# A change to a kernel

A Trainium2 kernel in Tile for eight cores. Each change is traced through the code before it is run; then its result is given, and at the end why.

## The inputs

From the reference program:

~~~python
kernel_name = 'mk_adaln_ffn_d1_seqx_r4_6548fc'
~~~

The reference program's inputs, by name, type and shape, before any split over the cores:

~~~text
x: bfloat16 [2, 1024, 256]
cond_512: bfloat16 [2, 128]
L0_cond_W_dec: bfloat16 [128, 7710]
L0_cond_b_dec: bfloat16 [7710]
L0_cond_V: bfloat16 [30, 256]
L0_ffn_gate_w: bfloat16 [8, 256]
L0_ffn_lb_bias: bfloat16 [8]
L0_ffn_w1: bfloat16 [8, 256, 256]
L0_ffn_w2: bfloat16 [8, 256, 256]
L0_ffn_cfc: bfloat16 [256, 256]
L0_ffn_cproj: bfloat16 [256, 256]
~~~

## The kernel

This version passes the check below.

~~~python
from concourse import bass, mybir
from concourse.kernels.custom_comms.operand import DstId, remote_transfer
from concourse.libnrt import PhysicalAddress, get_dma_mask_from_physical, logical_to_physical_core_id
F32 = mybir.dt.float32
BF = mybir.dt.bfloat16
ALU = mybir.AluOpType
ACTF = mybir.ActivationFunctionType
ENG = mybir.EngineType
N_CORES = 8
ALL = ("core_a", "core_b", "hbm")
def input_shard_spec():
    return {
        "x": ("core_a", ("core_b", "hbm"), None),
        "L0_ffn_w1": (ALL, None, None),
        "L0_ffn_w2": (ALL, None, None),
        "L0_ffn_cfc": (ALL, None),
        "L0_ffn_cproj": (ALL, None),
    }
def _phys(arm, rank):
    return logical_to_physical_core_id(arm.logical - arm.logical % N_CORES + rank, arm.node_id_4 & 1, trn_type="TRN2")
def _engines(arm, src, dst):
    return get_dma_mask_from_physical(_phys(arm, src), _phys(arm, dst))
def _routes(arm, ranks, per):
    me, taken, found = arm.pa.phys, 0, {}
    todo = [(bin(get_dma_mask_from_physical(me, _phys(arm, d))).count("1"), d) for d in ranks]
    for _, d in sorted(todo):
        ph = _phys(arm, d)
        free = get_dma_mask_from_physical(me, ph) & ~taken
        mask = sum(1 << e for e in [e for e in range(16) if free >> e & 1][:per])
        taken |= mask
        pa = PhysicalAddress.from_phys(ph)
        found[d] = (DstId(rid=pa.rid, pnc=pa.pnc), mask)
    return found
def kernel(tc, ins, outs):
    nc = tc.nc
    x, cond, W, bdec, V = ins["x"], ins["cond_512"], ins["L0_cond_W_dec"], ins["L0_cond_b_dec"], ins["L0_cond_V"]
    gw, lb, w1, w2 = ins["L0_ffn_gate_w"], ins["L0_ffn_lb_bias"], ins["L0_ffn_w1"], ins["L0_ffn_w2"]
    cfc, cproj = ins["L0_ffn_cfc"], ins["L0_ffn_cproj"]
    out = outs[0]
    with tc.sbuf_pool(name="sb", bufs=1) as sb, tc.psum_pool(name="ps", bufs=1) as ps:
        def T(shape, name, dt=BF):
            return sb.tile(shape, dt, name=name)
        def P(shape, name, tag, dt=F32):
            return ps.tile(shape, dt, name=name, tag=tag)
        mm, tp = nc.tensor.matmul, nc.tensor.transpose
        vcopy, acopy = nc.vector.tensor_copy, nc.scalar.copy
        Ud = T([128, 2, 32], "Ud", F32)
        Ad = T([128, 2, 256], "Ad")
        Ash = T([32, 256], "Ash")
        wd0 = T([128, 8, 256], "wd0")
        wd1 = T([128, 8, 256], "wd1")
        cpd = T([128, 8, 64], "cpd")
        og = T([128, 2, 8, 256], "og")
        Wt = T([128, 960], "Wt")
        muT = T([128, 2], "muT")
        mown = T([128, 1], "mown")
        V_ = T([30, 256], "V_")
        gwn = T([8, 256], "gwn")
        w1n = T([128, 2, 256], "w1n")
        w2n = T([128, 2, 256], "w2n")
        cpn = T([32, 256], "cpn")
        xn = T([128, 2, 256], "xn")
        cfn = T([32, 256], "cfn")
        Wl = T([128, 32], "Wl")
        bdl = T([128, 32], "bdl")
        bd = T([128, 2, 32], "bd")
        Ut = T([128, 2, 32], "Ut", F32)
        lb17 = T([128, 17], "lb17")
        one = T([128, 1], "one")
        ident = T([128, 128], "ident")
        dz = T([128, 512], "dz")
        Uf = T([128, 8, 32], "Uf", F32)
        Uh = T([128, 2, 32], "Uh")
        Ul = T([128, 2, 32], "Ul")
        e30 = T([128, 32], "e30")
        VT = T([128, 2, 40], "VT")
        sg = T([128, 2, 9], "sg", F32)
        pe = T([128, 2, 8], "pe", F32)
        rd = T([128, 2, 1], "rd", F32)
        with tc.manual_schedule(engines={ENG.SP, ENG.Activation, ENG.Pool, ENG.DVE}):
            nc.vector.memset(dz[:], 0.0)
            nc.vector.memset(ident[:], 0.0)
            nc.vector.memset(bd[:], 0.0)
            nc.vector.memset(Wl[:], 0.0)
            nc.vector.memset(bdl[:], 0.0)
            nc.vector.memset(bdl[0:1, 30:31], 1.0)
            nc.scalar.preload_act_table_set("natural_log_exp_and_others")
            for arm in tc.SwitchCoreId([ENG.SP]):
                r = arm.logical % N_CORES
                nc.sync.dma_start(out=Wt[:], in_=W[:, r * 960:(r + 1) * 960])
            nc.scalar.dma_start(out=muT[:], in_=cond.rearrange("b m -> m b"))
            nc.sync.dma_start(out=xn[:], in_=x[0].rearrange("(t p) d -> p t d", p=128))
            nc.scalar.dma_start(out=V_[:], in_=V[:, :])
            nc.sync.dma_start(out=w2n[:], in_=w2[0].rearrange("(t p) h -> p t h", p=128))
            nc.sync.dma_start(out=w1n[:], in_=w1[0].rearrange("(t p) d -> p t d", p=128))
            for arm in tc.SwitchCoreId([ENG.SP]):
                b = arm.logical % N_CORES // 4
                nc.sync.dma_start(out=mown[:], in_=cond[b:b + 1, :].rearrange("b m -> m b"))
            nc.sync.dma_start(out=cfn[:], in_=cfc[:, :])
            nc.vector.memset(lb17[:], 0.0)
            nc.vector.memset(lb17[0:1, 16:17], 1e30)
            nc.sync.dma_start(out=lb17[0:1, 8:16], in_=lb[:].unsqueeze(0))
            nc.sync.dma_start(out=cpn[:], in_=cproj[:, :])
            nc.gpsimd.dma_start(out=gwn[:], in_=gw[:, :])
            nc.gpsimd.affine_select(out=ident[:], in_=ident[:], pattern=[[-1, 128]], compare_op=ALU.not_equal, fill=1.0, base=0, channel_multiplier=1)
            nc.gpsimd.dma_start(out=bd[:, :, 0:30], in_=bdec[0:7680].rearrange("(p t k) -> p t k", p=128, t=2))
            nc.gpsimd.dma_start(out=Wl[:, 0:30], in_=W[:, 7680:7710])
            nc.gpsimd.dma_start(out=bdl[0:1, 0:30], in_=bdec[7680:7710].unsqueeze(0))
            nc.vector.memset(Uf[:], 0.0)
            nc.vector.memset(e30[:], 0.0)
            nc.vector.memset(e30[0:1, 30:31], 1.0)
            nc.vector.memset(one[:], 1.0)
            nc.vector.memset(VT[:], 0.0)
            nc.vector.memset(sg[:], 1e-6)
        ob = T([128, 2, 256], "ob")
        w1T = T([128, 2, 256], "w1T")
        cT = T([128, 2, 64], "cT")
        As = T([32, 256], "As")
        Ss = T([32, 32], "Ss")
        ws0 = T([128, 256], "ws0")
        ws1 = T([128, 256], "ws1")
        xT = T([128, 2, 256], "xT")
        GT = T([32, 17], "GT", F32)
        z = T([128, 256], "z", F32)
        zb = T([32, 256], "zb")
        top = T([128, 2, 8], "top", F32)
        wt = T([128, 2, 10], "wt", F32)
        lw = T([128, 2, 10], "lw", F32)
        cap = T([128, 2, 9], "cap", F32)
        dg = T([128, 2, 128], "dg")
        sx = T([128, 2, 8, 32], "sx")
        zs = T([128, 2, 256], "zs")
        rsh = T([128, 2, 256], "rsh")
        hsh = T([128, 2, 256], "hsh")
        mu32 = T([128, 2, 16], "mu32")
        with tc.manual_schedule(engines={ENG.PE, ENG.DVE, ENG.Activation, ENG.Pool}):
            serial = iter(range(99))
            def dummy(n, tag, cols=256):
                pd = P([128, 512], f"pd{next(serial)}", tag)
                for _ in range(n):
                    mm(pd[:, 0:cols], lhsT=dz[:, 0:128], rhs=dz[:, 0:cols], start=True, stop=True)
            def turned(dst, src, b):
                for a in range(2):
                    mm(dst[:, a * 128:(a + 1) * 128], lhsT=src[:, a, b], rhs=ident[:], start=True, stop=True)
            halves = slice(0, 128), slice(128, 256)
            dummy(12, "po1")
            vcopy(mu32[:], muT[:].unsqueeze(2).to_broadcast([128, 2, 16]))
            psU = [P([128, 120], f"psU{half}", ("m0", "m1")[half]) for half in range(2)]
            for half, copy in enumerate((vcopy, acopy)):
                for j in range(4):
                    mm(psU[half][32 * j:32 * j + 32], lhsT=mu32[:].rearrange("m b c -> m (b c)"), rhs=Wt[:, 240 * j + 120 * half:240 * j + 120 * half + 120], start=True, stop=True, tile_position=(0, 32 * j))
                copy(Uf[:, 4 * half:4 * half + 4, 0:30], psU[half][:].rearrange("p (i k) -> p i k", k=30))
            for t, copy in enumerate((vcopy, acopy)):
                px = P([128, 256], f"px{t}", ("h0", "h1")[t])
                for a in range(2):
                    mm(px[:, halves[a]], lhsT=xn[:, a, t::2], rhs=ident[:], start=True, stop=True)
                copy(xT[:, t], px[:])
            p20 = P([128, 256], "pw20", "h2")
            turned(p20, w2n, halves[0])
            acopy(ws0[:], p20[:])
            psV = P([128, 2, 40], "psV", "m0", BF)
            for t in range(2):
                tp(psV[:, t, 0:30], V_[:, halves[t]], ident[0:30, 0:30])
                tp(psV[:, t, 32:40], gwn[:, halves[t]], ident[0:8, 0:8])
            vcopy(VT[:, :, 0:30], psV[:, :, 0:30])
            vcopy(VT[:, :, 32:40], psV[:, :, 32:40])
            pw1 = [P([128, 256], f"pw1{b}", ("h3", "h0")[b]) for b in range(2)]
            for b in range(2):
                turned(pw1[b], w1n, halves[b])
                acopy(w1T[:, b], pw1[b][:])
            with tc.collective(replica_groups=[list(range(8))], shared_outs=[Ud[:], Ad[:], Ash[:], wd0[:], wd1[:], cpd[:]], sems=10) as cc:
                i0 = cc.remote_dma_broadcast_einops(
                    Ud[:], Uf[0::4],
                    remote_sem=cc.sems[0], rearrange="R (j s) (p t) k -> s (R j p) t k", sizes={"t": 2, "j": 4})
                cc.wait_inc(cc.sems[0], i0, acquire=[Ud[:]])
                i2 = []
                i2.append(cc.remote_dma_broadcast_einops(wd0[:], ws0[:], remote_sem=cc.sems[5], local_sem=cc.sems[7], repeat="R p f -> S p R f"))
                nc.vector.tensor_tensor(out=Uh[:], in0=Ud[:], in1=bd[:], op=ALU.add)
                nc.gpsimd.tensor_tensor(out=Ut[:], in0=Ud[:], in1=bd[:], op=ALU.add)
                nc.vector.tensor_tensor(out=Ul[:], in0=Ut[:], in1=Uh[:], op=ALU.subtract)
                psZ = [P([128, 128], f"psZ{n}", ("m1", "po0")[n]) for n in range(2)]
                def zpart(u, rhs, **how):
                    for n in range(2):
                        for j in range(4):
                            mm(psZ[n][32 * j:32 * j + 32], lhsT=u, rhs=rhs(n), start=how.get("start", False), stop=how.get("stop", False), tile_position=(0, 32 * j))
                for t in range(2):
                    zpart(Uh[:, t], lambda n: xT[:, t, halves[n]], start=(t == 0))
                zpart(Wl[:], lambda n: mown[:].to_broadcast([128, 128]))
                zpart(bdl[:], lambda n: one[:].to_broadcast([128, 128]))
                for t in range(2):
                    zpart(Ul[:, t], lambda n: xT[:, t, halves[n]], stop=(t == 1))
                vcopy(z[:, 0:128], psZ[0][:])
                psG = P([32, 17], "psG", "m0")
                mm(psG[:], lhsT=e30[:], rhs=lb17[:], start=True, stop=False, skip_group_check=True)
                for t in range(2):
                    mm(psG[:, 0:16], lhsT=VT[:, t, 0:32], rhs=VT[:, t, 32:40].unsqueeze(1).to_broadcast([128, 2, 8]), start=False, stop=(t == 1), skip_group_check=True)
                acopy(GT[:], psG[:])
                acopy(z[:, 128:256], psZ[1][:])
                psA = P([32, 256], "psA", "po1")
                for t in range(2):
                    mm(psA[:], lhsT=VT[:, t, 0:32], rhs=w1T[:, t, :], start=(t == 0), stop=(t == 1))
                acopy(As[:], psA[:])
                p21 = P([128, 256], "pw21", "h0")
                turned(p21, w2n, halves[1])
                vcopy(ws1[:], p21[:])
                psL = [P([128, 17], f"psL{t}", ("h1", "h2")[t]) for t in range(2)]
                for t in range(2):
                    mm(psL[t][:], lhsT=z[0:32, t * 128:(t + 1) * 128], rhs=GT[:], start=True, stop=True)
                    nc.scalar.activation(out=pe[:, t, 0:8], in_=psL[t][:, 0:8], func=ACTF.Exp, scale=-1.0)
                pc = P([128, 2, 2, 32], "pc", "m1")
                for i, own in enumerate((cfn, cpn)):
                    for b in range(2):
                        mm(pc[:, i, b, :], lhsT=own[:, halves[b]], rhs=ident[0:32, 0:32], start=True, stop=True)
                acopy(cT[:], pc[:].rearrange("p i b c -> p i (b c)"))
                po = [P([128, 256], f"po{t}", f"po{t}") for t in range(2)]
                def residual(t):
                    mm(po[t][:], lhsT=ident[:], rhs=xn[:, t, :], start=True, stop=False, skip_group_check=True)
                residual(0)
                residual(1)
                dummy(3, "h3")
                psS = P([32, 32], "psS", "h0")
                for t in range(2):
                    mm(psS[:], lhsT=VT[:, t, 0:32], rhs=cT[:, 0, 32 * t:32 * t + 32], start=(t == 0), stop=(t == 1))
                dummy(5, "h3")
                vts, vstt, vrec = nc.vector.tensor_scalar, nc.vector.scalar_tensor_tensor, nc.vector.reciprocal
                chain = [
                    lambda t: nc.vector.max(out=top[:, t, :], in_=psL[t][:, 8:16]),
                    lambda t: vts(out=cap[:, t, :], in0=psL[t][:, 8:17], scalar1=top[:, t, 1:2], scalar2=1e-30, op0=ALU.is_ge, op1=ALU.max),
                    lambda t: vts(out=pe[:, t, 0:8], in0=pe[:, t, 0:8], scalar1=1e30, scalar2=1.0, op0=ALU.min, op1=ALU.add),
                    lambda t: vrec(out=sg[:, t, 0:8], in_=pe[:, t, 0:8]),
                    lambda t: vstt(out=wt[:, t, 0:9], in0=sg[:, t, :], scalar=1.0, in1=cap[:, t, :], op0=ALU.mult, op1=ALU.min, accum_out=wt[:, t, 9:10]),
                ]
                for i, t in ((2, 0), (0, 0), (3, 0), (1, 0), (2, 1), (0, 1), (4, 0), (3, 1), (1, 1), (4, 1)):
                    chain[i](t)
                experts = slice(0, 4), slice(4, 8)
                def root(t, g):
                    nc.scalar.activation(out=sx[:, t, experts[g], :], in_=lw[:, t, experts[g]].unsqueeze(2).to_broadcast([128, 4, 32]), func=ACTF.Exp, scale=0.5)
                def diagonal(t):
                    vts(out=dg[:, t, :], in0=ident[:], scalar1=rd[:, t, :], scalar2=None, op0=ALU.mult)
                for t in range(2):
                    nc.scalar.activation(out=lw[:, t, :], in_=wt[:, t, :], func=ACTF.Ln)
                    if t == 0:
                        acopy(Ss[:], psS[:])
                    nc.scalar.activation(out=rd[:, t, :], in_=lw[:, t, 9:10], func=ACTF.Exp, scale=-0.5)
                    for g in range(2):
                        root(t, g)
                    if t == 0:
                        diagonal(0)
                for arm in tc.SwitchCoreId([ENG.Pool]):
                    r = arm.logical % N_CORES
                    cc.remote_dma_fused([
                        remote_transfer(dst_ids=[to], dma_engine_mask=mask, remote_sem=cc.sems[1].sem, src=As[:], dst=Ad[32 * (r % 4):32 * (r % 4) + 32, r // 4, :])
                        for to, mask in _routes(arm, range(N_CORES), 2).values()], local_sem=cc.sems[2])
                i2.append(cc.remote_dma_broadcast_einops(wd1[:], ws1[:], remote_sem=cc.sems[6], local_sem=cc.sems[4], repeat="R p f -> S p R f"))
                i3 = cc.remote_dma_broadcast_einops(Ash[:].rearrange("p (r f) -> p r f", r=8), Ss[:], remote_sem=cc.sems[3], local_sem=cc.sems[8], repeat="R p f -> S p R f")
                i4 = cc.remote_dma_broadcast_einops(cpd[:], cT[:, 1], remote_sem=cc.sems[9], repeat="R p f -> S p R f")
                nc.gpsimd.tensor_copy(zb[:], z[0:32, :])
                cc.wait_inc(cc.sems[1], 16, acquire=[Ad[:]])
                cc.wait_inc(cc.sems[3], i3, acquire=[Ash[:]])
                cc.wait_inc(cc.sems[5], i2[0], acquire=[wd0[:]])
                cc.wait_inc(cc.sems[6], i2[1], acquire=[wd1[:]])
                cc.wait_inc(cc.sems[9], i4, acquire=[cpd[:]])
                cc.wait_inc(cc.sems[8], 16, acquire_for_writing=[Ss[:]])
                cc.wait_inc(cc.sems[2], 16, acquire_for_writing=[As[:]])
                cc.wait_inc(cc.sems[4], 16, acquire_for_writing=[ws1[:]])
                cc.wait_inc(cc.sems[7], 16, acquire_for_writing=[ws0[:]])
            def weight(t, gs, tag):
                psB = P([128, len(gs), 128], f"psB{t}{gs[0]}", tag)
                for i, g in enumerate(gs):
                    mm(psB[:, i, :], lhsT=sx[:, t, experts[g], :].rearrange("p j k -> p (j k)"), rhs=dg[:, t, :], start=True, stop=True)
                return psB
            def scale(t, gs, psB):
                nc.vector.tensor_tensor(out=zs[:, gs[0]:gs[0] + len(gs), halves[t]], in0=psB[:], in1=z[:, halves[t]].unsqueeze(1).to_broadcast([128, len(gs), 128]), op=ALU.mult)
            rr, hd = T([128, 2, 4, 2, 2, 128], "rr"), T([128, 2, 4, 2, 2, 128], "hd")
            def layer1(t, gs, tags):
                ph = [P([128, len(gs), 2, 128], f"ph{t}{gs[0]}{j}", tags[j]) for j in range(4)]
                for i, g in enumerate(gs):
                    for h in range(2):
                        for j in range(4):
                            mm(ph[j][:, i, h, :], lhsT=Ad[32 * j:32 * j + 32, g, halves[h]], rhs=zs[32 * j:32 * j + 32, g, halves[t]], start=True, stop=True)
                return [(rr[:, t, j, gs[0]:gs[0] + len(gs)], ph[j], hd[:, t, j, gs[0]:gs[0] + len(gs)]) for j in range(4)]
            def vrelu(u):
                vts(out=u[0], in0=u[1][:], scalar1=0.0, scalar2=None, op0=ALU.max)
            def relu(u):
                nc.scalar.activation(out=u[0], in_=u[1][:], func=ACTF.Relu)
            def square(u, eng=nc.vector):
                eng.tensor_tensor(out=u[2], in0=u[0], in1=u[0], op=ALU.mult)
            def layer2(t, g, j, last=False):
                for h in range(2):
                    mm(po[t][:], lhsT=hd[:, t, j, g, h, :], rhs=(wd0, wd1)[h][:, 4 * g + j, :], start=False, stop=(last and h == 1), skip_group_check=True)
            def shared2(t):
                for h in range(2):
                    mm(po[t][:], lhsT=hsh[:, h, halves[t]], rhs=cpd[:, :, 32 * h:32 * h + 32], start=False, stop=(t == 0 and h == 1), skip_group_check=True)
            pB0, pB1 = weight(0, [0], "m0"), weight(0, [1], "m1")
            dummy(3, "h3")
            scale(0, [0], pB0)
            scale(0, [1], pB1)
            diagonal(1)
            ua = layer1(0, [0], ["h0", "h1", "h2", "h3"])
            pB2 = weight(1, [0, 1], "m0")
            psh = P([128, 2, 256], "psh", "m1")
            for h in range(2):
                mm(psh[:, h, :], lhsT=Ash[:, halves[h]], rhs=zb[:], start=True, stop=True)
            ub = layer1(0, [1], ["h0", "h1", "h2", "m0"])
            relu(ua[0])
            vrelu(ua[1])
            relu(ua[2])
            square(ua[0])
            relu(ua[3])
            scale(1, [0, 1], pB2)
            for j in (1, 2, 3):
                square(ua[j])
            nc.scalar.activation(out=rsh[:], in_=psh[:], func=ACTF.Relu)
            nc.vector.tensor_tensor(out=hsh[:], in0=rsh[:], in1=rsh[:], op=ALU.mult)
            for j in range(4):
                relu(ub[j])
                square(ub[j])
            for j in range(3):
                layer2(0, 0, j)
            uc = layer1(1, [0, 1], ["h3", "m1", "h0", "h1"])
            layer2(0, 0, 3)
            relu(uc[0])
            square(uc[0], nc.gpsimd)
            vrelu(uc[3])
            relu(uc[1])
            relu(uc[2])
            for j in (3, 1, 2):
                square(uc[j])
            shared2(1)
            for j in range(4):
                layer2(0, 1, j)
            shared2(0)
            acopy(ob[:, 0, :], po[0][:])
            for j in (3, 1, 0, 2):
                for g in range(2):
                    layer2(1, g, j, j == 2 and g == 1)
            acopy(ob[:, 1, :], po[1][:])
        pieces = [(0, 0, 128)] + [(1, 0, 48), (1, 48, 96), (1, 96, 128)]
        with tc.collective(replica_groups=[list(range(8))], shared_outs=[og[:]], sems=len(pieces)) as cc:
            for arm in tc.SwitchCoreId([ENG.Pool, ENG.SP]):
                r = arm.logical % N_CORES
                if r:
                    pa = PhysicalAddress.from_phys(_phys(arm, 0))
                    for i, (t, lo, hi) in enumerate(pieces):
                        cc.remote_dma(og[lo:hi, t, r, :], ob[lo:hi, t, :], remote_sem=cc.sems[i], pid=pa.pnc, routing_id=pa.rid, dma_engine_mask=_engines(arm, r, 0))
                else:
                    total = sum(bin(_engines(arm, s, 0)).count("1") for s in range(1, N_CORES))
                    to = out.rearrange("b (r t p) d -> t p (b r) d", r=4, p=128)
                    cc.wait_entry_barrier(synchronizes=[og[:]])
                    with tc.manual_schedule(engines={ENG.SP}):
                        for i, (t, lo, hi) in enumerate(pieces):
                            if lo == 0:
                                nc.sync.dma_start(out=to[t, :, 0, :], in_=ob[:, t, :])
                            cc.wait_inc(cc.sems[i], total, acquire=[og[lo:hi, t]])
                            nc.sync.dma_start(out=to[t, lo:hi, 1:8, :], in_=og[lo:hi, t, 1:8])
~~~

## The check

Each version is built for the chip and then run in the instruction-level simulator with its race detector on. The run must end, and the outputs must be finite and agree with the reference within bounds. A version can fail by a data race, a semaphore race, a deadlock, NaN or inf, wrong values, a read of memory that it has not written, or a refusal by the build. The simulator fills memory that was never written with NaN and refuses most reads of bytes that still belong to an earlier tile. Tile gives a tile its slot at its first write; tiles of one tag take their slots in the order in which the code first writes them, while other ready work may be reordered; a deadlock over slots is found when the kernel is built.

## Change 1, to the kernel above

~~~diff
--- before.py
+++ after.py
@@ -114,7 +114,8 @@
             nc.vector.memset(sg[:], 1e-6)
         ob = T([128, 2, 256], "ob")
         w1T = T([128, 2, 256], "w1T")
-        cT = T([128, 2, 64], "cT")
+        cfT = T([128, 2, 32], "cfT")
+        cpT = T([128, 2, 32], "cpT")
         As = T([32, 256], "As")
         Ss = T([32, 32], "Ss")
         ws0 = T([128, 256], "ws0")
@@ -168,6 +169,9 @@
             for b in range(2):
                 turned(pw1[b], w1n, halves[b])
                 acopy(w1T[:, b], pw1[b][:])
+            pcf = P([128, 2, 32], "pcf", "h1")
+            for b in range(2):
+                mm(pcf[:, b, :], lhsT=cfn[:, halves[b]], rhs=ident[0:32, 0:32], start=True, stop=True)
             with tc.collective(replica_groups=[list(range(8))], shared_outs=[Ud[:], Ad[:], Ash[:], wd0[:], wd1[:], cpd[:]], sems=10) as cc:
                 i0 = cc.remote_dma_broadcast_einops(
                     Ud[:], Uf[0::4],
@@ -176,6 +180,7 @@
                 i2 = []
                 i2.append(cc.remote_dma_broadcast_einops(wd0[:], ws0[:], remote_sem=cc.sems[5], local_sem=cc.sems[7], repeat="R p f -> S p R f"))
                 nc.vector.tensor_tensor(out=Uh[:], in0=Ud[:], in1=bd[:], op=ALU.add)
+                vcopy(cfT[:], pcf[:])
                 nc.gpsimd.tensor_tensor(out=Ut[:], in0=Ud[:], in1=bd[:], op=ALU.add)
                 nc.vector.tensor_tensor(out=Ul[:], in0=Ut[:], in1=Uh[:], op=ALU.subtract)
                 psZ = [P([128, 128], f"psZ{n}", ("m1", "po0")[n]) for n in range(2)]
@@ -200,6 +205,10 @@
                 for t in range(2):
                     mm(psA[:], lhsT=VT[:, t, 0:32], rhs=w1T[:, t, :], start=(t == 0), stop=(t == 1))
                 acopy(As[:], psA[:])
+                psS = P([32, 32], "psS", "h3")
+                for t in range(2):
+                    mm(psS[:], lhsT=VT[:, t, 0:32], rhs=cfT[:, t, :], start=(t == 0), stop=(t == 1))
+                vcopy(Ss[:], psS[:])
                 p21 = P([128, 256], "pw21", "h0")
                 turned(p21, w2n, halves[1])
                 vcopy(ws1[:], p21[:])
@@ -207,21 +216,31 @@
                 for t in range(2):
                     mm(psL[t][:], lhsT=z[0:32, t * 128:(t + 1) * 128], rhs=GT[:], start=True, stop=True)
                     nc.scalar.activation(out=pe[:, t, 0:8], in_=psL[t][:, 0:8], func=ACTF.Exp, scale=-1.0)
-                pc = P([128, 2, 2, 32], "pc", "m1")
-                for i, own in enumerate((cfn, cpn)):
-                    for b in range(2):
-                        mm(pc[:, i, b, :], lhsT=own[:, halves[b]], rhs=ident[0:32, 0:32], start=True, stop=True)
-                acopy(cT[:], pc[:].rearrange("p i b c -> p i (b c)"))
+                pcp = P([128, 2, 32], "pcp", "m1")
+                for b in range(2):
+                    mm(pcp[:, b, :], lhsT=cpn[:, halves[b]], rhs=ident[0:32, 0:32], start=True, stop=True)
+                acopy(cpT[:], pcp[:])
                 po = [P([128, 256], f"po{t}", f"po{t}") for t in range(2)]
                 def residual(t):
                     mm(po[t][:], lhsT=ident[:], rhs=xn[:, t, :], start=True, stop=False, skip_group_check=True)
                 residual(0)
                 residual(1)
-                dummy(3, "h3")
-                psS = P([32, 32], "psS", "h0")
-                for t in range(2):
-                    mm(psS[:], lhsT=VT[:, t, 0:32], rhs=cT[:, 0, 32 * t:32 * t + 32], start=(t == 0), stop=(t == 1))
-                dummy(5, "h3")
+                dummy(4, "m0")
+                for arm in tc.SwitchCoreId([ENG.Pool]):
+                    r = arm.logical % N_CORES
+                    cc.remote_dma_fused([
+                        remote_transfer(dst_ids=[to], dma_engine_mask=mask, remote_sem=cc.sems[1].sem, src=As[:], dst=Ad[32 * (r % 4):32 * (r % 4) + 32, r // 4, :])
+                        for to, mask in _routes(arm, range(N_CORES), 2).values()], local_sem=cc.sems[2])
+                i3 = cc.remote_dma_broadcast_einops(Ash[:].rearrange("p (r f) -> p r f", r=8), Ss[:], remote_sem=cc.sems[3], local_sem=cc.sems[8], repeat="R p f -> S p R f")
+                i2.append(cc.remote_dma_broadcast_einops(wd1[:], ws1[:], remote_sem=cc.sems[6], local_sem=cc.sems[4], repeat="R p f -> S p R f"))
+                nc.gpsimd.tensor_copy(zb[:], z[0:32, :])
+                i4 = cc.remote_dma_broadcast_einops(cpd[:], cpT[:].rearrange("p b c -> p (b c)"), remote_sem=cc.sems[9], repeat="R p f -> S p R f")
+                cc.wait_inc(cc.sems[3], i3, acquire=[Ash[:]])
+                cc.wait_inc(cc.sems[1], 16, acquire=[Ad[:]])
+                psh = [P([128, 256], f"psh{h}", ("h0", "h3")[h]) for h in range(2)]
+                for h in range(2):
+                    mm(psh[h][:], lhsT=Ash[:, halves[h]], rhs=zb[:], start=True, stop=True)
+                dummy(4, "m0")
                 vts, vstt, vrec = nc.vector.tensor_scalar, nc.vector.scalar_tensor_tensor, nc.vector.reciprocal
                 chain = [
                     lambda t: nc.vector.max(out=top[:, t, :], in_=psL[t][:, 8:16]),
@@ -235,28 +254,22 @@
                 experts = slice(0, 4), slice(4, 8)
                 def root(t, g):
                     nc.scalar.activation(out=sx[:, t, experts[g], :], in_=lw[:, t, experts[g]].unsqueeze(2).to_broadcast([128, 4, 32]), func=ACTF.Exp, scale=0.5)
+                def vrelu(u):
+                    vts(out=u[0], in0=u[1][:], scalar1=0.0, scalar2=None, op0=ALU.max)
+                def arelu(u):
+                    nc.scalar.activation(out=u[0], in_=u[1][:], func=ACTF.Relu)
                 def diagonal(t):
                     vts(out=dg[:, t, :], in0=ident[:], scalar1=rd[:, t, :], scalar2=None, op0=ALU.mult)
                 for t in range(2):
                     nc.scalar.activation(out=lw[:, t, :], in_=wt[:, t, :], func=ACTF.Ln)
-                    if t == 0:
-                        acopy(Ss[:], psS[:])
                     nc.scalar.activation(out=rd[:, t, :], in_=lw[:, t, 9:10], func=ACTF.Exp, scale=-0.5)
                     for g in range(2):
                         root(t, g)
                     if t == 0:
                         diagonal(0)
-                for arm in tc.SwitchCoreId([ENG.Pool]):
-                    r = arm.logical % N_CORES
-                    cc.remote_dma_fused([
-                        remote_transfer(dst_ids=[to], dma_engine_mask=mask, remote_sem=cc.sems[1].sem, src=As[:], dst=Ad[32 * (r % 4):32 * (r % 4) + 32, r // 4, :])
-                        for to, mask in _routes(arm, range(N_CORES), 2).values()], local_sem=cc.sems[2])
-                i2.append(cc.remote_dma_broadcast_einops(wd1[:], ws1[:], remote_sem=cc.sems[6], local_sem=cc.sems[4], repeat="R p f -> S p R f"))
-                i3 = cc.remote_dma_broadcast_einops(Ash[:].rearrange("p (r f) -> p r f", r=8), Ss[:], remote_sem=cc.sems[3], local_sem=cc.sems[8], repeat="R p f -> S p R f")
-                i4 = cc.remote_dma_broadcast_einops(cpd[:], cT[:, 1], remote_sem=cc.sems[9], repeat="R p f -> S p R f")
-                nc.gpsimd.tensor_copy(zb[:], z[0:32, :])
-                cc.wait_inc(cc.sems[1], 16, acquire=[Ad[:]])
-                cc.wait_inc(cc.sems[3], i3, acquire=[Ash[:]])
+                        vrelu((rsh[:, 0], psh[0]))
+                        arelu((rsh[:, 1], psh[1]))
+                nc.gpsimd.tensor_tensor(out=hsh[:], in0=rsh[:], in1=rsh[:], op=ALU.mult)
                 cc.wait_inc(cc.sems[5], i2[0], acquire=[wd0[:]])
                 cc.wait_inc(cc.sems[6], i2[1], acquire=[wd1[:]])
                 cc.wait_inc(cc.sems[9], i4, acquire=[cpd[:]])
@@ -279,10 +292,6 @@
                         for j in range(4):
                             mm(ph[j][:, i, h, :], lhsT=Ad[32 * j:32 * j + 32, g, halves[h]], rhs=zs[32 * j:32 * j + 32, g, halves[t]], start=True, stop=True)
                 return [(rr[:, t, j, gs[0]:gs[0] + len(gs)], ph[j], hd[:, t, j, gs[0]:gs[0] + len(gs)]) for j in range(4)]
-            def vrelu(u):
-                vts(out=u[0], in0=u[1][:], scalar1=0.0, scalar2=None, op0=ALU.max)
-            def relu(u):
-                nc.scalar.activation(out=u[0], in_=u[1][:], func=ACTF.Relu)
             def square(u, eng=nc.vector):
                 eng.tensor_tensor(out=u[2], in0=u[0], in1=u[0], op=ALU.mult)
             def layer2(t, g, j, last=False):
@@ -290,46 +299,39 @@
                     mm(po[t][:], lhsT=hd[:, t, j, g, h, :], rhs=(wd0, wd1)[h][:, 4 * g + j, :], start=False, stop=(last and h == 1), skip_group_check=True)
             def shared2(t):
                 for h in range(2):
-                    mm(po[t][:], lhsT=hsh[:, h, halves[t]], rhs=cpd[:, :, 32 * h:32 * h + 32], start=False, stop=(t == 0 and h == 1), skip_group_check=True)
+                    mm(po[t][:], lhsT=hsh[:, h, halves[t]], rhs=cpd[:, :, 32 * h:32 * h + 32], start=False, stop=False, skip_group_check=True)
             pB0, pB1 = weight(0, [0], "m0"), weight(0, [1], "m1")
-            dummy(3, "h3")
+            dummy(3, "h2")
             scale(0, [0], pB0)
+            diagonal(1)
             scale(0, [1], pB1)
-            diagonal(1)
             ua = layer1(0, [0], ["h0", "h1", "h2", "h3"])
             pB2 = weight(1, [0, 1], "m0")
-            psh = P([128, 2, 256], "psh", "m1")
-            for h in range(2):
-                mm(psh[:, h, :], lhsT=Ash[:, halves[h]], rhs=zb[:], start=True, stop=True)
-            ub = layer1(0, [1], ["h0", "h1", "h2", "m0"])
-            relu(ua[0])
-            vrelu(ua[1])
-            relu(ua[2])
-            square(ua[0])
-            relu(ua[3])
             scale(1, [0, 1], pB2)
+            for j in range(4):
+                arelu(ua[j])
+                square(ua[j])
+            shared2(0)
+            ub = layer1(0, [1], ["m1", "h0", "h1", "m0"])
+            for j in range(3):
+                arelu(ub[j])
+            square(ub[0])
+            vrelu(ub[3])
             for j in (1, 2, 3):
-                square(ua[j])
-            nc.scalar.activation(out=rsh[:], in_=psh[:], func=ACTF.Relu)
-            nc.vector.tensor_tensor(out=hsh[:], in0=rsh[:], in1=rsh[:], op=ALU.mult)
+                square(ub[j])
+            shared2(1)
             for j in range(4):
-                relu(ub[j])
-                square(ub[j])
-            for j in range(3):
                 layer2(0, 0, j)
-            uc = layer1(1, [0, 1], ["h3", "m1", "h0", "h1"])
-            layer2(0, 0, 3)
-            relu(uc[0])
+            uc = layer1(1, [0, 1], ["h2", "h3", "m1", "h0"])
+            arelu(uc[0])
             square(uc[0], nc.gpsimd)
             vrelu(uc[3])
-            relu(uc[1])
-            relu(uc[2])
+            arelu(uc[1])
+            arelu(uc[2])
             for j in (3, 1, 2):
                 square(uc[j])
-            shared2(1)
             for j in range(4):
-                layer2(0, 1, j)
-            shared2(0)
+                layer2(0, 1, j, j == 3)
             acopy(ob[:, 0, :], po[0][:])
             for j in (3, 1, 0, 2):
                 for g in range(2):
~~~

### Trace

**Step 1. The hunks in order.**
- `cT` [128,2,64] becomes `cfT` and `cpT`, each [128,2,32] bf16.
- New `pcf` on tag h1, before the collective.
- New `vcopy(cfT[:], pcf[:])` on the Vector engine.
- `psS` moves to tag h3 after `psA`. Its copy to `Ss` becomes a `vcopy`.
- `pc` shrinks to `pcp` (m1). The dummies move to m0. The As, Ss, ws1 and cpT sends move up, as do the waits on sems 3 and 1. `psh` becomes two tiles on h0 and h3.
- `vrelu` and `arelu` are defined earlier. The relus of `psh` sit in the t == 0 branch. The square into `hsh` goes to Pool.
- The tail has new tags, orders and stop flags.

**Step 2. Names and layout.** Old `cT[:,0,32t:32t+32]` was `pc[:,0,b=t,:]`; `cfT[:, t, :]` is filled from `pcf[:, b, :]` with the same operands. Old `cT[:,1]` was the (b c) view; `cpT[:].rearrange("p b c -> p (b c)")` gives the same 64 columns. SBUF bytes are equal: 128 + 128 per partition against 256. No use of `cT`, `pc` or `relu` is left: every tail call is `arelu` or `vrelu`. `vts` is assigned before `vrelu` is defined, and all calls come later.

**Step 3. Tags, in first-write order.**
- h0: px0, pw1[1], pw21, psh0, ua0, ub1, uc3.
- h1: px1, pcf, psL0, ua1, ub2.
- h2: pw20, psL1, dummy, ua2, uc0.
- h3: pw1[0], psS, psh1, ua3, uc1.
- m0: psU0, psV, psG, two dummies, pB0, pB2, ub3.
- m1: psU1, psZ0, pcp, pB1, ub0, uc2.
- po0: psZ1, then po0. po1: the first dummy, psA, then po1.

The largest tile, `uc`, is [128,2,2,128] fp32: 2 x 2 x 128 x 4 = 2048 bytes, one bank.

**Step 4. Can a slot wait close a cycle in the early part?** `pcf` needs px1 released by `copy(xT[:, t], px[:])`, issued earlier. psL0 needs pcf read by `vcopy(cfT...)`, which follows `Uh` on Vector and waits only for PE work already issued. `psS` on h3 needs pw1[0] read by `acopy(w1T[:, 0]...)`, before the collective. psh0 needs pw21 read by `vcopy(ws1...)`, and psh1 needs psS read by `vcopy(Ss...)`; both precede the chain on Vector. The m0 dummies need psG read by `acopy(GT...)`. Every release stands earlier in its own queue and depends only on earlier PE work.

**Step 5. Does the early wait on Ash and Ad hang across ranks?** PE reaches `psh` only after `zb` and the sem 3 data. The senders need As (Activation copy of psA), Ss and ws1 (Vector copies), z (both halves copied) and cpT (Activation copy of pcp). PE has issued psA, psS, pw21, psL and pcp before `psh`, so no send depends on `psh`. Both waits follow all four of this rank's moved sends. Each rank can send before it blocks.

**Step 6. Semaphores.** Sem 1 receives from 8 ranks over at most two engines each, which matches the constant 16 and the unchanged `_routes(..., 2)`. `i2[1]` is still wd1 on sem 6, since the append order inside `i2` is unchanged even though i3 is now issued before it. Sems 5, 6, 9 and local sems 8, 2, 4, 7 keep their single waits. As, Ss, ws1 and cpT are never rewritten after their sends, so an early send has no later writer to meet.

**Step 7. Does each read follow its arrival?** `psh` reads Ash after `cc.wait_inc(cc.sems[3], i3, acquire=[Ash[:]])`. `layer1` reads Ad long after the sem 1 acquire. `shared2(0)` reads cpd and `layer2` reads wd0 and wd1, all emitted after the acquires of sems 9, 5 and 6. These order the reads.

**Step 8. The relu of psh.** The two calls are indented under `if t == 0:`, so they run once: Vector reads h0 into rsh[:,0], Activation reads h3 into rsh[:,1]. Both halves are written before Pool's `hsh` product. Is a product on Pool legal? `rsh` and `hsh` are SBUF tiles, and the Trainium skill's PSUM page bars GpSimd only from PSUM. Tile puts waits on both writers.

**Step 9. The tail for cycles.** PE order: pB0, pB1, dummy, ua, pB2, shared2(0), ub, shared2(1), layer2(0,0), uc. Vector order: scale(0,[0]), diagonal(1), scale(0,[1]), scale(1), then the ua squares.
- First trip: ua needs zs of g=0 from scale(0,[0]), which needs only pB0. The dummy on h2 needs psL1 released by the chain.
- Middle: pB2 needs pB0 released and dg[:,1]; both Vector instructions come before scale(1). ub0 on m1 needs pB1 read by scale(0,[1]). ub3 on m0 needs pB2 read by scale(1). ub1 and ub2 need `arelu(ua[0])` and `arelu(ua[1])`, issued before the ub relus.
- Last: uc on h2, h3, m1, h0 needs ua2, ua3, ub0, ub1 read, all by Activation relus standing earlier. `layer2(0,0,j)` needs the ua squares, likewise earlier.

No cycle appears.

**Step 10. Row tiles in one bank.** `layer1` spreads j over four different banks in ua, ub and uc. Where another j reuses a bank (ua0 then ub1 on h0, ub0 then uc2 on m1), a relu read separates the writes. The dummy on h2 uses all 128 rows, so it overlaps ua2's row group; the skill's TensorE page says matmuls start and complete in program order. That leaves no two disjoint row tiles writing one bank unordered.

**Step 11. Accumulation.** po0: residual with start, shared2(0), four layer2(0,0), then layer2(0,1,j) with stop at j == 3, h == 1, and only then the copy to `ob`. po1: residual, shared2(1), then layer2(1,...) ending at j == 2, g == 1. No other start enters those banks after the residuals. All `hd` slices are squared: ua 0-3, ub 0-3, uc 0,3,1,2, each after its relu. The sums contain the same terms, reordered in fp32.

**Step 12. Weighing.** No fault was found. The riskiest new access is `psh` on h0 and h3 in the middle of the collective; it is closed by the early `acquire=[Ash[:]]` and by the `vcopy` of ws1 and Ss freeing the banks. What remains open is how the unseen `wait_inc` places its waits, though any engine seems to reach them after the sends. The forecast is a pass.

Verdict before the run: it passes the check (chance of passing: 83 in 100).

### Result

The version passed the check.

## Why change 1 passed

A near version read memory that it had not written, or went out of bounds:

~~~text
concourse.bass_interp.WorkerFailure: Worker process crashed during simulation: 1 (exit code 1), 2 (exit code 1), 3 (exit code 1), 4 (exit code 1), 5 (exit code 1), 6 (exit code 1), 7 (exit code 1), 8 (exit code 1)
Worker 1 raised RuntimeError: Attempt to read data for sbuf tensor Ash_102 (id: 8) accessed memory that's uninitialized
(The other workers' errors are in this exception's `raised`, and on stderr.)
~~~

From that version to this one:

~~~diff
--- before.py
+++ after.py
@@ -227,4 +227,15 @@
                 residual(1)
                 dummy(4, "m0")
+                for arm in tc.SwitchCoreId([ENG.Pool]):
+                    r = arm.logical % N_CORES
+                    cc.remote_dma_fused([
+                        remote_transfer(dst_ids=[to], dma_engine_mask=mask, remote_sem=cc.sems[1].sem, src=As[:], dst=Ad[32 * (r % 4):32 * (r % 4) + 32, r // 4, :])
+                        for to, mask in _routes(arm, range(N_CORES), 2).values()], local_sem=cc.sems[2])
+                i3 = cc.remote_dma_broadcast_einops(Ash[:].rearrange("p (r f) -> p r f", r=8), Ss[:], remote_sem=cc.sems[3], local_sem=cc.sems[8], repeat="R p f -> S p R f")
+                i2.append(cc.remote_dma_broadcast_einops(wd1[:], ws1[:], remote_sem=cc.sems[6], local_sem=cc.sems[4], repeat="R p f -> S p R f"))
+                nc.gpsimd.tensor_copy(zb[:], z[0:32, :])
+                i4 = cc.remote_dma_broadcast_einops(cpd[:], cpT[:].rearrange("p b c -> p (b c)"), remote_sem=cc.sems[9], repeat="R p f -> S p R f")
+                cc.wait_inc(cc.sems[3], i3, acquire=[Ash[:]])
+                cc.wait_inc(cc.sems[1], 16, acquire=[Ad[:]])
                 psh = [P([128, 256], f"psh{h}", ("h0", "h3")[h]) for h in range(2)]
                 for h in range(2):
@@ -259,16 +270,5 @@
                         vrelu((rsh[:, 0], psh[0]))
                         arelu((rsh[:, 1], psh[1]))
-                for arm in tc.SwitchCoreId([ENG.Pool]):
-                    r = arm.logical % N_CORES
-                    cc.remote_dma_fused([
-                        remote_transfer(dst_ids=[to], dma_engine_mask=mask, remote_sem=cc.sems[1].sem, src=As[:], dst=Ad[32 * (r % 4):32 * (r % 4) + 32, r // 4, :])
-                        for to, mask in _routes(arm, range(N_CORES), 2).values()], local_sem=cc.sems[2])
-                i3 = cc.remote_dma_broadcast_einops(Ash[:].rearrange("p (r f) -> p r f", r=8), Ss[:], remote_sem=cc.sems[3], local_sem=cc.sems[8], repeat="R p f -> S p R f")
-                i2.append(cc.remote_dma_broadcast_einops(wd1[:], ws1[:], remote_sem=cc.sems[6], local_sem=cc.sems[4], repeat="R p f -> S p R f"))
-                nc.gpsimd.tensor_copy(zb[:], z[0:32, :])
-                i4 = cc.remote_dma_broadcast_einops(cpd[:], cpT[:].rearrange("p b c -> p (b c)"), remote_sem=cc.sems[9], repeat="R p f -> S p R f")
                 nc.gpsimd.tensor_tensor(out=hsh[:], in0=rsh[:], in1=rsh[:], op=ALU.mult)
-                cc.wait_inc(cc.sems[1], 16, acquire=[Ad[:]])
-                cc.wait_inc(cc.sems[3], i3, acquire=[Ash[:]])
                 cc.wait_inc(cc.sems[5], i2[0], acquire=[wd0[:]])
                 cc.wait_inc(cc.sems[6], i2[1], acquire=[wd1[:]])
~~~

The riskiest place is the early shared-expert product `mm(psh[h][:], lhsT=Ash[:, halves[h]], rhs=zb[:], ...)`, now issued in the middle of the collective. `Ash` is filled by the peers' pushes, and `zb` by a Pool copy. In this version the send `i3`, `nc.gpsimd.tensor_copy(zb[:], z[0:32, :])` and `cc.wait_inc(cc.sems[3], i3, acquire=[Ash[:]])` all stand above that product. The deciding rule is a settled fact of the tools: by default `wait_inc` executes nothing and makes this core's later reads and writes of the acquired buffer wait for the count. Its place relative to the reader is therefore everything.

The near version shows this. Its `psh` loop stood above the moved block, so the declaration covered no `psh` read, and the message shows that bytes of `Ash` were still unfilled at the read. Its message names the tensor: "Attempt to read data for sbuf tensor Ash_102" that is uninitialized. `zb` was read there before its copy too, but the message does not name it.

The move up brings no cycle. The sends need `As`, `Ss`, `ws1` and `cpT`, and the Pool queue also needs `z` for `zb`; all come from work issued before `psh`. The slots of `psh` on h0 and h3 are freed by `vcopy(ws1[:], p21[:])` and `vcopy(Ss[:], psS[:])`, also earlier.

On a chip. No chip run of this version is shown, and a pass in the simulator leaves that open.

The trace in hindsight. Step 7 decided it, with step 5 for the absence of a cycle.

Step 4 is false: `cfT`'s copy "waits only for PE work already issued", and releases depend "only on earlier PE work". That copy follows `Uh`, which reads `Ud`, acquired on `cc.sems[0]` from the cores' pushes. No cycle follows, because `i0` sends `Uf`, written earlier.

Step 9 is false in "which needs only pB0": `scale` also reads `z`, already written.

Step 12 is false in "any engine seems to reach them after the sends": no engine reaches a `wait_inc` here; the later accesses of the acquired buffers wait. Step 5's "before it blocks" leans on the same guess, which step 12 calls open; the tools' rule settles it.

Step 6's 16 rests on `_routes` finding two free engines for every destination; the pass supports that.

To carry over. When a read of a remotely filled buffer is moved earlier inside a collective, check that the send and the `wait_inc` with that buffer in `acquire=` stand above the read, and that every send can issue without that read.
